# A change to a kernel

A Trainium2 kernel in Tile for eight cores. Each change is traced through the code before it is run; then its result is given, and at the end why.

## The inputs

From the reference program:

~~~python
kernel_name = 'mk_adaln_d1_jaxref_r8_0b6c38'
~~~

The reference program's inputs, by name, type and shape, before any split over the cores:

~~~text
L0_attn_x: bfloat16 [8, 512, 256]
L0_attn_W_Q: bfloat16 [16, 128, 256]
L0_attn_W_K: bfloat16 [16, 128, 256]
L0_attn_W_V: bfloat16 [16, 128, 256]
L0_attn_W_O: bfloat16 [16, 256, 128]
L0_ffn_Wg: bfloat16 [256, 8]
L0_ffn_bg: bfloat16 [8]
L0_ffn_Wgate: bfloat16 [6, 256, 128]
L0_ffn_bgate: bfloat16 [6, 128]
L0_ffn_Wup: bfloat16 [6, 256, 128]
L0_ffn_bup: bfloat16 [6, 128]
L0_ffn_Wdown: bfloat16 [6, 128, 256]
L0_ffn_bdown: bfloat16 [6, 256]
L0_ffn_Ws_up: bfloat16 [256, 256]
L0_ffn_bs_up: bfloat16 [256]
L0_ffn_Ws_down: bfloat16 [256, 256]
L0_ffn_bs_down: bfloat16 [256]
L0_c: bfloat16 [8, 256]
L0_wmod: bfloat16 [256, 1536]
~~~

## The kernel

This version passes the check below.

~~~python
import math
import concourse.bass as bass
import concourse.tile as tile
from concourse import mybir
from concourse.libnrt import ArmIdentity, get_dma_mask_from_physical
F32 = mybir.dt.float32
BF = mybir.dt.bfloat16
ACT = mybir.ActivationFunctionType
ALU = mybir.AluOpType
AX = mybir.AxisListType
POOL = mybir.EngineType.Pool
NH, DH, D, S = 16, 128, 256, 512
NT = 4
TS = ((0, 1, 2), (3,))
NE, H = 6, 128
SCALE = 1.0 / math.sqrt(DH)
EPS = 1e-5
def input_shard_spec():
    b = ("core_a", "core_b", "hbm")
    return {"L0_attn_x": (b, None, None), "L0_c": (b, None)}
def kernel(tc: tile.TileContext, ins: dict, outs: list) -> None:
    nc = tc.nc
    out = outs[0]
    x = ins["L0_attn_x"]
    with (
        tc.sbuf_pool(name="const", bufs=1) as cst,
        tc.sbuf_pool(name="work", bufs=3) as wk,
        tc.psum_pool(name="ps", bufs=8) as ps,
    ):
        xs = cst.tile([128, NT, D], BF, name="xs")
        rows = cst.tile([14, 128], BF, name="rows")
        wmod = cst.tile([128, 2, 6 * D], BF, name="wmod")
        WT = cst.tile([128, 3, 2, NH, 128], BF, name="WT")
        WoT = cst.tile([128, NH, D], BF, name="WoT")
        wg = cst.tile([128, 2, 8], BF, name="wg")
        bg = cst.tile([128, 8], BF, name="bg")
        wga = cst.tile([128, 2, NE, H], BF, name="wga")
        wup = cst.tile([128, 2, NE, H], BF, name="wup")
        wsu = cst.tile([128, 2, 2 * H], BF, name="wsu")
        wdn = cst.tile([128, NE + 2, D], BF, name="wdn")
        bdn = cst.tile([128, D], BF, name="bdn")
        xr = x[0].rearrange("(t p) d -> p t d", p=128)
        cT = cst.tile([128, 2], BF, name="cT")
        nc.sync.dma_start(out=xs[:, 0:2, :], in_=xr[:, 0:2, :])
        nc.scalar.dma_start(out=xs[:, 2:4, :], in_=xr[:, 2:4, :])
        nc.scalar.dma_start(out=cT[:], in_=ins["L0_c"][0].rearrange("(k p) -> p k", p=128))
        wmr = ins["L0_wmod"].rearrange("(k p) n -> p k n", p=128)
        def load_t(name, a, b):
            w = ins["L0_attn_" + name][a:b].rearrange("h r c -> (h r) c")
            if name == "W_O":
                dst = WoT[:, a:b, :].rearrange("p h d -> p (h d)")[:, None, :]
            else:
                dst = WT[:, ("W_Q", "W_K", "W_V").index(name), :, a:b, :].rearrange("p k h e -> p k (h e)")
            nc.sync.dma_start_transpose(out=dst, in_=w)
        nc.sync.dma_start(out=wmod[:, :, 0:2 * D], in_=wmr[:, :, 0:2 * D])
        for a, b in ((0, 2), (2, 4)):
            for name in ("W_Q", "W_K", "W_V"):
                load_t(name, a, b)
        nc.sync.dma_start(out=wmod[:, :, 2 * D:], in_=wmr[:, :, 2 * D:])
        for a, b in ((4, 8), (8, 16)):
            for name in ("W_Q", "W_K", "W_V"):
                load_t(name, a, b)
        load_t("W_O", 0, 8)
        def load_ffn(i):
            if i == 0:
                nc.sync.dma_start(out=rows[0:6, :], in_=ins["L0_ffn_bgate"][:, :])
                nc.sync.dma_start(out=rows[6:12, :], in_=ins["L0_ffn_bup"][:, :])
                nc.sync.dma_start(out=rows[12:14, :], in_=ins["L0_ffn_bs_up"][:].rearrange("(a b) -> a b", a=2))
                nc.sync.dma_start(out=bdn[0:6, :], in_=ins["L0_ffn_bdown"][:, :])
                nc.sync.dma_start(out=bdn[6:7, :], in_=ins["L0_ffn_bs_down"][None, :])
            elif i == 1:
                nc.sync.dma_start(out=wdn[:, 0:NE], in_=ins["L0_ffn_Wdown"].rearrange("n p d -> p n d"))
                nc.sync.dma_start(out=wdn[:, NE:], in_=ins["L0_ffn_Ws_down"].rearrange("(n p) d -> p n d", p=128))
            elif i == 2:
                nc.sync.dma_start(out=wg[:], in_=ins["L0_ffn_Wg"].rearrange("(k p) n -> p k n", p=128))
                nc.sync.dma_start(out=bg[0:1, :], in_=ins["L0_ffn_bg"][None, :])
                nc.sync.dma_start(out=wsu[:], in_=ins["L0_ffn_Ws_up"].rearrange("(k p) n -> p k n", p=128))
            else:
                k = i - 3
                for w, name in ((wga, "L0_ffn_Wgate"), (wup, "L0_ffn_Wup")):
                    nc.sync.dma_start(out=w[:, k], in_=ins[name].rearrange("n (k p) h -> k p n h", p=128)[k])
        ident = cst.tile([128, 128], BF, name="ident")
        nc.gpsimd.memset(ident[:], 1.0)
        nc.gpsimd.affine_select(ident[:], ident[:], [[1, 128]], ALU.is_equal, 0.0, base=0, channel_multiplier=-1)
        mhalf = cst.tile([128, NT], F32, name="mhalf")
        nc.gpsimd.memset(mhalf[:], -0.5)
        nc.gpsimd.memset(bdn[:], 0.0)
        nc.gpsimd.memset(bg[:], 0.0)
        ones = cst.tile([128, 128], BF, name="ones")
        nc.vector.memset(ones[:], 1.0)
        shift = cst.tile([128, 1], F32, name="shift")
        nc.vector.memset(shift[:], -18.0)
        V = cst.tile([128, NT, NH, 130], BF, name="V")
        sel = cst.tile([128, NE, 128], BF, name="sel")
        def ln_stats(src, tiles, name, side=lambda i: None):
            n = len(tiles)
            st = wk.tile([128, n, 6], F32, name="st" + name, tag="st")
            mv = wk.tile([128, n, 2], F32, name="mv" + name, tag="mv")
            rs = wk.tile([128, n], F32, name="rs" + name, tag="rs")
            for i, t in enumerate(tiles):
                nc.vector.bn_stats(st[:, i, :], src[:, t, :])
                side(i)
            for i in range(n):
                nc.vector.bn_aggr(mv[:, i, :], st[:, i, :])
            side(n)
            nc.vector.tensor_scalar(rs[:], mv[:, :, 1], EPS, None, ALU.add)
            nc.gpsimd.tensor_tensor(rs[:], rs[:], mhalf[:, 0:n], ALU.pow)
            return mv, rs
        def ln_apply(src, tiles, dst_bf, stats):
            mv, rs = stats
            for i, t in enumerate(tiles):
                nc.vector.tensor_scalar(dst_bf[:, i, :], src[:, t, :], mv[:, i, 0:1], rs[:, i:i + 1],
                                        ALU.subtract, ALU.mult)
        sc_e = cst.tile([128, 2], F32, name="sc_e")
        sc_r = cst.tile([128, 2], F32, name="sc_r")
        sc_f = cst.tile([128, 2], F32, name="sc_f")
        scT = cst.tile([128, 2, 3], BF, name="scT")
        mod = cst.tile([128, 12], F32, name="mod")
        diag = cst.tile([128, 4, 128], BF, name="diag")
        gab = [cst.tile([128, D], BF, name=f"gab{i}") for i in range(2)]
        gb = gab[1]
        rt = cst.tile([128, 14], F32, name="rt")
        def silu_c(i):
            if i == 0:
                nc.vector.tensor_scalar(sc_e[:], sc_e[:], 1.0, None, ALU.add)
            elif i == 1:
                nc.vector.reciprocal(sc_r[:], sc_e[:])
            else:
                nc.vector.tensor_tensor(scT[:, :, 0], cT[:], sc_r[:], ALU.mult)
        def mod_h():
            m_ps = ps.tile([128, 4], F32, name="m_psh", tag="b")
            for j in range(4):
                for k in range(2):
                    nc.tensor.matmul(m_ps[:, j:j + 1], wmod[:, k, j * 128:(j + 1) * 128], scT[:, k, 0:1],
                                     start=(k == 0), stop=(k == 1 and j < 2))
                if j >= 2:
                    nc.tensor.matmul(m_ps[:, j:j + 1], ones[0:1, :], ones[0:1, 0:1], start=False, stop=True)
            nc.vector.tensor_copy(mod[:, 0:4], m_ps[:])
        def silu_split():
            nc.vector.tensor_tensor(sc_f[:], cT[:], sc_r[:], ALU.mult)
            for i in range(3):
                if i:
                    nc.vector.tensor_copy(scT[:, :, i], sc_f[:])
                if i < 2:
                    nc.vector.tensor_tensor(sc_f[:], sc_f[:], scT[:, :, i], ALU.subtract)
        def mod_rest():
            m_ps = ps.tile([128, 8, 3], F32, name="m_psr", tag="b")
            for j in range(4, 12):
                for k in range(2):
                    c = (j if j < 6 else j + 4 if j < 8 else j - 2) * 128
                    w = wmod[:, k, c:c + 128]
                    nc.tensor.matmul(m_ps[:, j - 4, :], w, scT[:, k, :], start=(k == 0), stop=(k == 1))
            nc.vector.tensor_reduce(mod[:, 4:12], m_ps[:], AX.X, ALU.add)
            sg = cst.tile([128, 4], F32, name="gsign")
            m = mod[:, 4:8]
            nc.vector.tensor_scalar(sg[:], m, 0.0, 2.0, ALU.is_ge, ALU.mult)
            nc.vector.tensor_scalar(sg[:], sg[:], -1.0, None, ALU.add)
            nc.vector.tensor_tensor(m, m, sg[:], ALU.mult)
            nc.vector.tensor_scalar(m, m, 0.25, None, ALU.max)
            nc.vector.tensor_tensor(m, m, sg[:], ALU.mult)
            for k in range(4):
                nc.vector.tensor_scalar(diag[:, k, :], ident[:], mod[:, 4 + k:5 + k], None, ALU.mult)
            nc.vector.tensor_scalar(mod[:, 10:12], mod[:, 10:12], 1.0, None, ALU.add)
        def gate_row(i):
            g_ps = ps.tile([128, D], F32, name=f"g_ps{i}", tag="b")
            nc.tensor.matmul(g_ps[:], ones[:], diag[:, 2 * i:2 * i + 2, :].rearrange("p a b -> p (a b)"),
                             start=True, stop=True)
            nc.vector.tensor_copy(gab[i][:], g_ps[:])
        def bias_cols():
            rt_ps = ps.tile([128, 14], BF, name="rt_ps", tag="b")
            nc.tensor.transpose(rt_ps[:], rows[:], ident[0:14, 0:14])
            nc.vector.tensor_copy(rt[:], rt_ps[:])
        hn = cst.tile([128, NT, D], BF, name="hn")
        hT = cst.tile([128, 2, S], BF, name="hT")
        wdg = wdn
        bdg = bdn
        def LN1_b():
            for hf in range(2):
                c = slice(hf * 256, hf * 256 + 256)
                tps = [ps.tile([128, 256], BF, name=f"tp{k}{hf}", tag="b") for k in range(2)]
                for k in range(2):
                    for i in range(2):
                        nc.tensor.transpose(tps[k][:, i * 128:(i + 1) * 128], hn[:, hf * 2 + i, k * 128:(k + 1) * 128],
                                            ident[:])
                nc.scalar.activation(hT[:, 0, c], tps[0][:], ACT.Identity, bias=mod[:, 0:1], scale=mod[:, 2:3])
                nc.vector.tensor_scalar(hT[:, 1, c], tps[1][:], mod[:, 3:4], mod[:, 1:2], ALU.mult, ALU.add)
        QT = cst.tile([128, NH, S], BF, name="QT")
        KT = cst.tile([128, NH, S], BF, name="KT")
        zT = cst.tile([128, NH, S], BF, name="zT")
        def weights_o(h):
            nc.gpsimd.tensor_tensor(WoT[:, h:h + 2, :], WoT[:, h:h + 2, :],
                                    gab[0][:, None, :].broadcast_to([128, 2, D]), ALU.mult)
        def proj(h):
            for m, dst, eng in ((0, QT, "a"), (1, KT, "a")):
                p_ps = ps.tile([128, S], F32, name=f"qk{h}_{m}", tag="b")
                for k in range(2):
                    nc.tensor.matmul(p_ps[:], WT[:, m, k, h, :], hT[:, k, :], start=(k == 0), stop=(k == 1))
                if eng == "a":
                    nc.scalar.activation(dst[:, h, :], p_ps[:], ACT.Copy)
                else:
                    nc.vector.tensor_copy(dst[:, h, :], p_ps[:])
        def projv(h):
            for t2 in range(2):
                p_ps = ps.tile([128, 2, 2, 128], F32, name=f"v{h}_{t2}", tag="b")
                for i in range(2):
                    t = t2 * 2 + i
                    for k in range(2):
                        nc.tensor.matmul(p_ps[:, i], hT[:, k, t * 128:(t + 1) * 128], WT[:, 2, k, h:h + 2, :],
                                         start=(k == 0), stop=(k == 1))
                nc.vector.tensor_copy(V[:, t2 * 2:t2 * 2 + 2, h:h + 2, 0:128], p_ps[:])
        rls = cst.tile([128, NH, NT], F32, name="rls")
        pts = {}
        zs = {}
        def scores(h, half):
            q0, q1 = TS[half][0] * 128, TS[half][-1] * 128 + 128
            for bi, kts in enumerate(((0,), (1, 2)) if half == 0 else ((0, 1, 2, 3),)):
                n = sum(q1 - max(q0, kt * 128) for kt in kts)
                s_ps = ps.tile([128, n], F32, name=f"s{h}_{half}_{bi}", tag="b")
                P = wk.tile([128, n], BF, name=f"p{h}_{half}_{bi}", tag=f"P{n}_{bi}", bufs=4)
                off, dg = 0, []
                for kt in kts:
                    lo = max(q0, kt * 128)
                    w = q1 - lo
                    nc.tensor.matmul(s_ps[:, off:off + w], KT[:, h, kt * 128:(kt + 1) * 128], QT[:, h, lo:lo + w],
                                     start=True, stop=True)
                    for t in range(lo // 128, q1 // 128):
                        pts[(h, kt, t)] = P[:, off + t * 128 - lo:off + t * 128 - lo + 128]
                    if lo == kt * 128:
                        dg.append(off // 128)
                    off += w
                nc.scalar.activation(P[:], s_ps[:], ACT.Exp, bias=shift[:], scale=SCALE)
                d = P[:].rearrange("p (a b) -> p a b", b=128)[:, dg[0]:dg[-1] + 1:max(1, dg[-1] - dg[0]), :]
                nc.gpsimd.affine_select(d, d, [[0, len(dg)], [1, 128]], ALU.is_ge, 0.0, base=0, channel_multiplier=-1)
        def group(h, half):
            if half == 0:
                return [(h, t) for t in TS[0]], rls[:, h, 0:3], zT[:, h, 0:384]
            return [(h, 3), (h + 1, 3)], rls[:, h:h + 2, 3], zT[:, h:h + 2, 384:512]
        def pv(h, half):
            items, rl, _ = group(h, half)
            n = len(items)
            z_ps = ps.tile([128, n, 130], F32, name=f"z{h}_{half}", tag="b")
            for i, (g, t) in enumerate(items):
                for kt in range(t + 1):
                    nc.tensor.matmul(z_ps[:, i, 0:129], pts.pop((g, kt, t)), V[:, kt, g, 0:129], start=(kt == 0),
                                     stop=(kt == t))
            nc.vector.reciprocal(rl, z_ps[:, :, 128])
            z = wk.tile([128, n, 128], BF, name=f"zz{h}_{half}", tag=f"zz{half}", bufs=3)
            nc.vector.tensor_tensor(z[:], z_ps[:, :, 0:128], rl[:, :, None].broadcast_to([128, n, 128]), ALU.mult)
            if half == 0:
                nc.sync.dma_start_transpose(out=zT[:, h, 0:384].rearrange("p (a b) -> p a b", b=128),
                                            in_=z[:].rearrange("p a b -> p (a b)"))
            else:
                zs[(h, half)] = z
        def ztrans(h):
            items, _, dst = group(h, 1)
            t_ps = ps.tile([128, 2, 128], BF, name=f"zt{h}", tag="b")
            z = zs.pop((h, 1))
            for i in range(2):
                nc.tensor.transpose(t_ps[:, i, :], z[:, i, :], ident[:])
            if h < 12:
                nc.vector.tensor_copy(dst, t_ps[:])
            else:
                nc.scalar.activation(dst, t_ps[:], ACT.Copy)
        acc = {}
        def wout(h, half):
            if h == 0:
                for t in TS[half][0::2]:
                    n = min(2, TS[half][-1] + 1 - t)
                    a = ps.tile([128, n, D], F32, name=f"o{t}", tag="b")
                    for i in range(n):
                        acc[t + i] = a[:, i, :], i == 0
            for t in TS[half]:
                a, first = acc[t]
                nc.tensor.matmul(a, zT[:, h, t * 128:(t + 1) * 128], WoT[:, h, :],
                                 start=(h == 0 and first), stop=(h == NH - 1), skip_group_check=True)
            if h == NH - 1:
                for t in TS[half]:
                    nc.vector.tensor_tensor(x2[:, t, :], acc[t][0], xs[:, t, :], ALU.add)
        x2 = cst.tile([128, NT, D], F32, name="x2")
        TN = [len(t) for t in TS]
        ws = [cst.tile([128, TN[i], 8], BF, name=f"w{i}") for i in range(2)]
        for i in range(2):
            nc.vector.memset(ws[i][:], 1.0)
        h2T_ = [cst.tile([128, 2, TN[i] * 128], BF, name=f"h2T{i}") for i in range(2)]
        hid_ = [cst.tile([128, NE + 2, TN[i] * 128], BF, name=f"hid{i}") for i in range(2)]
        wT_ = [cst.tile([128, TN[i] * 128], BF, name=f"wT{i}") for i in range(2)]
        st2 = {}
        rtr = {}
        def ln2_stats(half, side=lambda i: None):
            st2[half] = ln_stats(x2, TS[half], f"2{half}", side)
        def ln2_norm(half):
            hn2 = wk.tile([128, TN[half], D], BF, name=f"hn2_{half}", tag=f"hn2{half}", bufs=1)
            ln_apply(x2, TS[half], hn2, st2[half])
            st2[half] = hn2
        def ln2_a(half):
            ln2_stats(half)
            ln2_norm(half)
        def ln2_b(half):
            hn2, h2T = st2[half], h2T_[half]
            tps = []
            for k in range(2):
                tp = ps.tile([128, TN[half] * 128], BF, name=f"tp2{half}_{k}", tag="b")
                tps.append(tp)
                for i in range(TN[half]):
                    nc.tensor.transpose(tp[:, i * 128:(i + 1) * 128], hn2[:, i, k * 128:(k + 1) * 128], ident[:])
            nc.scalar.activation(h2T[:, 0, :], tps[0][:], ACT.Identity, bias=mod[:, 8:9], scale=mod[:, 10:11])
            nc.vector.tensor_scalar(h2T[:, 1, :], tps[1][:], mod[:, 11:12], mod[:, 9:10], ALU.mult, ALU.add)
        def router_a(half):
            h2T, n = h2T_[half], TN[half]
            gt_ps = ps.tile([128, n, 8], F32, name=f"gt{half}", tag="b")
            for i in range(n):
                for k in range(2):
                    nc.tensor.matmul(gt_ps[:, i, :], h2T[:, k, i * 128:(i + 1) * 128], wg[:, k, :],
                                     start=(k == 0), stop=False)
                nc.tensor.matmul(gt_ps[:, i, :], ones[:], bg[:], start=False, stop=True)
            gl = wk.tile([128, n, 8], F32, name=f"gl{half}", tag=f"gl{half}", bufs=1)
            srt = wk.tile([128, n, 8], F32, name=f"srt{half}", tag=f"srt{half}", bufs=1)
            msk = wk.tile([128, n, 8], F32, name=f"msk{half}", tag=f"msk{half}", bufs=1)
            sm = wk.tile([128, n], F32, name=f"sm{half}", tag=f"sm{half}", bufs=1)
            for i in range(n):
                nc.vector.max(srt[:, i, :], gt_ps[:, i, :])
            nc.vector.tensor_tensor(gl[:], gt_ps[:], srt[:, :, 0:1].broadcast_to([128, n, 8]), ALU.subtract)
            nc.scalar.activation(gl[:], gl[:], ACT.Tanh, scale=0.5)
            nc.vector.tensor_tensor(msk[:], gt_ps[:], srt[:, :, 5:6].broadcast_to([128, n, 8]), ALU.is_ge)
            rtr[half] = gl, msk, sm
        def router_c(half):
            gl, msk, sm = rtr[half]
            nc.vector.scalar_tensor_tensor(msk[:], gl[:], 1.0, msk[:], ALU.add, ALU.mult)
            nc.vector.tensor_scalar(gl[:], gl[:], -1.0, 1.0, ALU.mult, ALU.add)
            nc.vector.reciprocal(gl[:], gl[:])
        def router_d(half):
            for i in range(3):
                router_e(half, i)
        def router_e(half, i):
            gl, msk, sm = rtr[half]
            if i == 0:
                nc.vector.tensor_tensor(gl[:], msk[:], gl[:], ALU.mult)
            if i == 1:
                nc.vector.tensor_reduce(sm[:], gl[:], AX.X, ALU.add)
            if i < 2:
                return
            nc.vector.reciprocal(sm[:], sm[:])
            nc.vector.tensor_tensor(ws[half][:, :, 0:6], gl[:, :, 0:6],
                                    sm[:, :, None].broadcast_to([128, TN[half], 6]), ALU.mult)
        def router_b(half):
            w_ps = ps.tile([8, TN[half] * 128], BF, name=f"wps{half}", tag="b")
            for i in range(TN[half]):
                nc.tensor.transpose(w_ps[:, i * 128:(i + 1) * 128], ws[half][:, i, :], ident[:])
            nc.scalar.activation(wT_[half][0:8, :], w_ps[:], ACT.Copy)
        y = hn
        gus = {}
        def gu_mm(half, n):
            hid, h2T, N = hid_[half], h2T_[half], TN[half] * 128
            if half == 0:
                gu = [ps.tile([128, N], F32, name=f"gu{half}_{n}_{j}", tag="b")[:] for j in range(2)]
            else:
                t = ps.tile([128, 2, N], F32, name=f"gu{half}_{n}", tag="b")
                gu = [t[:, 0], t[:, 1]]
            for j in range(2):
                for k in range(2):
                    w = (wga, wup)[j][:, k, n, :] if n < NE else wsu[:, k, j * 128:(j + 1) * 128]
                    nc.tensor.matmul(gu[j], w, h2T[:, k, :], start=(k == 0), stop=(k == 1))
            if n < NE:
                sg = wk.tile([128, N], BF, name=f"sg{half}_{n}", tag=f"sg{half}", bufs=2)
                nc.scalar.activation(sg[:], gu[0], ACT.Silu, bias=rt[:, n:n + 1])
                gus[(half, n)] = gu, sg
            else:
                for j in range(2):
                    nc.scalar.activation(hid[:, NE + j, :], gu[j], ACT.Silu, bias=rt[:, 12 + j:13 + j])
        def gu_dve(half, n):
            if n < NE:
                gu, sg = gus.pop((half, n))
                nc.vector.scalar_tensor_tensor(hid_[half][:, n, :], gu[1], rt[:, 6 + n:7 + n], sg[:], ALU.add, ALU.mult)
        def ffn_gu(half, n):
            gu_mm(half, n)
            gu_dve(half, n)
        def ffn_w(half, n):
            m, N = (1, 3)[half], TN[half] * 128
            wb = ps.tile([128, m, N], F32, name=f"wb{half}_{n}", tag="b")
            for j in range(m):
                nc.tensor.matmul(wb[:, j], sel[:, n + j, :], wT_[half][:], start=True, stop=True)
            wbs = wk.tile([128, m, N], BF, name=f"wbs{half}_{n}", tag="wbs", bufs=3)
            nc.scalar.activation(wbs[:], wb[:], ACT.Copy)
            h = hid_[half][:, n:n + m, :]
            nc.vector.tensor_tensor(h, h, wbs[:], ALU.mult)
        def ffn_down(half, i):
            hid, wT, t = hid_[half], wT_[half], TS[half][i]
            y_ps = ps.tile([128, D], F32, name=f"y{half}_{i}", tag="b")
            order = [NE, NE + 1] + list(range(NE))
            for n in order:
                nc.tensor.matmul(y_ps[:], hid[:, n, i * 128:(i + 1) * 128], wdg[:, n, :], start=(n == NE), stop=False)
            nc.tensor.matmul(y_ps[:], wT[:, i * 128:(i + 1) * 128], bdg[:], start=False, stop=True)
            nc.vector.tensor_tensor(y[:, t, :], y_ps[:], x2[:, t, :], ALU.add)
        def last_tile(p, what):
            if "s" in what:
                scores(2 * p, 1)
                scores(2 * p + 1, 1)
            if "v" in what:
                pv(2 * p - 2, 1)
            if "z" in what and p >= 2:
                ztrans(2 * p - 4)
            for g in (2 * p - 10, 2 * p - 9) if "o" in what else ():
                wout(g, 1)
        def row_check():
            ok = wk.tile([128, 2, NH * NT], BF, name="ok", tag="ok", bufs=1)
            r = rls[:].rearrange("p a b -> p (a b)")
            nc.gpsimd.tensor_scalar(ok[:, 0], r, 1e-22, None, ALU.is_ge)
            nc.gpsimd.tensor_scalar(ok[:, 1], r, 1e22, None, ALU.is_le)
            return ok
        def row_total(ok):
            c_ps = ps.tile([1, 2 * NH * NT], F32, name="c_ps", tag="b")
            nc.tensor.matmul(c_ps[:], ones[:, 0:1], ok[:].rearrange("p a b -> p (a b)"), start=True, stop=True)
            flag = cst.tile([1, 1], mybir.dt.int32, name="flag")
            with nc.allow_low_precision("an exact integer count"):
                nc.vector.tensor_reduce(flag[:], c_ps[:], AX.X, ALU.add)
            return flag
        def safe_attention():
            nc.vector.tensor_copy(x2[:], xs[:])
            with tc.For_i(0, NH) as h:
                hs = bass.ds(h, 1)
                for t in range(NT):
                    n = (t + 1) * 128
                    s_ps = ps.tile([128, n], F32, name=f"fs{t}", tag="b")
                    nc.tensor.matmul(s_ps[:], QT[:, hs, t * 128:n], KT[:, hs, 0:n], start=True, stop=True)
                    sm = wk.tile([128, S], F32, name=f"fsm{t}", tag="fsm", bufs=2)
                    nc.scalar.activation(sm[:, 0:n], s_ps[:], ACT.Copy, scale=SCALE)
                    nc.gpsimd.affine_select(sm[:, n - 128:n], sm[:, n - 128:n], [[-1, 128]], ALU.is_ge, -1e9, base=0,
                                            channel_multiplier=1)
                    mx = wk.tile([128, 2], F32, name=f"fmx{t}", tag="fmx", bufs=1)
                    nc.vector.tensor_reduce(mx[:, 0:1], sm[:, 0:n], AX.X, ALU.max)
                    nc.vector.tensor_scalar(sm[:, 0:n], sm[:, 0:n], mx[:, 0:1], None, ALU.subtract)
                    nc.scalar.activation(sm[:, 0:n], sm[:, 0:n], ACT.Exp, accum_out=mx[:, 1:2])
                    nc.vector.reciprocal(mx[:, 1:2], mx[:, 1:2])
                    P = wk.tile([128, S], BF, name=f"fp{t}", tag="P512_0", bufs=4)
                    nc.vector.tensor_scalar(P[:, 0:n], sm[:, 0:n], mx[:, 1:2], None, ALU.mult)
                    t_ps = ps.tile([128, n], BF, name=f"ft{t}", tag="b")
                    for kt in range(t + 1):
                        nc.tensor.transpose(t_ps[:, kt * 128:(kt + 1) * 128], P[:, kt * 128:(kt + 1) * 128], ident[:])
                    PT = wk.tile([128, S], BF, name=f"fpt{t}", tag="P512_0", bufs=4)
                    nc.vector.tensor_copy(PT[:, 0:n], t_ps[:])
                    z_ps = ps.tile([128, 128], F32, name=f"fz{t}", tag="b")
                    for kt in range(t + 1):
                        nc.tensor.matmul(z_ps[:], V[:, kt, hs, 0:128], PT[:, kt * 128:(kt + 1) * 128],
                                         start=(kt == 0), stop=(kt == t))
                    nc.vector.tensor_copy(zT[:, hs, t * 128:n], z_ps[:])
                    o_ps = ps.tile([128, D], F32, name=f"fo{t}", tag="b")
                    nc.tensor.matmul(o_ps[:], zT[:, hs, t * 128:n], WoT[:, hs, :], start=True, stop=True)
                    nc.vector.tensor_tensor(x2[:, t, :], x2[:, t, :], o_ps[:], ALU.add)
        def redo():
            safe_attention()
            for half in range(2):
                ln2_a(half)
                ln2_b(half)
                if half == 0:
                    router_a(0)
                    router_c(0)
                    router_d(0)
                    router_b(0)
                    for n in range(4):
                        ffn_gu(0, n)
        def prep_ffn(n):
            if n < NE + 2:
                nc.gpsimd.tensor_tensor(wdg[:, n], wdn[:, n], gb[:], ALU.mult)
            else:
                nc.gpsimd.tensor_tensor(bdg[:], bdn[:], gb[:], ALU.mult)
        gath = cst.tile([128, 7, NT, D], BF, name="gath")
        def warm(name, n, cols=256):
            d_ps = ps.tile([128, cols], F32, name="warm" + name, tag="b")
            for i in range(n):
                nc.tensor.matmul(d_ps[:].rearrange("p (a b) -> p a b", b=128), ones[:],
                                 ones[:, None, :].broadcast_to([128, cols // 128, 128]), start=True, stop=True)
        def at(f, h, *a):
            if 0 <= h < NH:
                f(h, *a)
        nc.gpsimd.memset(V[:, :, 0:2, 128:130], 1.0)
        ALL = {mybir.EngineType.PE, POOL, mybir.EngineType.SP, mybir.EngineType.DVE, mybir.EngineType.Activation}
        with tc.manual_schedule(engines=ALL):
            nc.scalar.activation(sc_e[:], cT[:], ACT.Exp, scale=-1.0)
            st1 = [ln_stats(xs, (0, 1), "1a"), ln_stats(xs, (2, 3), "1b", lambda i: silu_c(i))]
            ln_apply(xs, (0, 1), hn, st1[0])
            warm("a", 21)
            mod_h()
            ln_apply(xs, (2, 3), hn[:, 2:4, :], st1[1])
            warm("b", 3)
            LN1_b()
            nc.gpsimd.memset(V[:, :, 2:NH, 128:130], 1.0)
            warm("d", 3)
            silu_split()
        with tc.manual_schedule(engines={mybir.EngineType.PE, POOL, mybir.EngineType.SP}):
            proj(0)
            projv(0)
            proj(1)
            wouts = {h: (h - 6,) for h in range(6, 10)} | {10: (4, 5), 11: (6, 7), 12: (8, 9)}
            wouts |= {h: (h - 3,) for h in range(13, 16)} | {17: (13,), 18: (14,), 19: (15,)}
            for h in range(NH + 4):
                if 4 <= h < 8 or 9 <= h < 13:
                    weights_o(2 * (h - 4 - h // 9))
                at(scores, h, 0)
                if h % 2 == 1:
                    at(projv, h + 1)
                at(pv, h - 1, 0)
                at(proj, h + 2)
                for g in wouts.get(h, ()):
                    wout(g, 0)
                if h == 0:
                    mod_rest()
                if h == 2:
                    gate_row(0)
                if h == 4:
                    load_t("W_O", 8, 16)
                if 5 <= h < 10:
                    load_ffn(h - 5)
                if h == 1:
                    nc.gpsimd.memset(sel[:], 1.0)
                if h == 3:
                    for w in wT_:
                        nc.gpsimd.memset(w[:], 0.0)
                if h == 2:
                    nc.gpsimd.affine_select(sel[:], sel[:], [[1, NE], [0, 128]], ALU.is_equal, 0.0, base=0,
                                            channel_multiplier=-1)
                if h == 8:
                    gate_row(1)
                    bias_cols()
                if 9 <= h < 18:
                    prep_ffn(h - 9)
                if h >= NH - 1:
                    last_tile(h - NH + 1, "s" if h < NH else "sv" if h == NH else "svz")
        with tc.manual_schedule(engines={mybir.EngineType.PE, POOL, mybir.EngineType.DVE, mybir.EngineType.Activation}):
            last_tile(5, "svzo")
            last_tile(6, "s")
            ln2_stats(0)
            last_tile(6, "vzo")
            last_tile(7, "s")
            ln2_norm(0)
            last_tile(7, "vzo")
            ln2_b(0)
            nc.scalar.activation(sc_e[:], h2T_[0][:, 0, 0:2], ACT.Silu)
            last_tile(8, "v")
            wout(6, 1)
            wout(7, 1)
            wout(8, 1)
            wout(9, 1)
            last_tile(8, "z")
            router_a(0)
            wout(10, 1)
            wout(11, 1)
            gu_mm(0, 0)
            last_tile(9, "z")
            gu_mm(0, 1)
            ok = row_check()
            wout(12, 1)
            wout(13, 1)
            router_c(0)
            gu_dve(0, 0)
            wout(14, 1)
            wout(15, 1)
            router_e(0, 0)
            ln2_stats(1, lambda i: router_e(0, i + 1))
            nc.gpsimd.memset(gath[:, :, 0, 0], 0.0)
            gu_mm(0, 2)
            gu_dve(0, 1)
            warm("e", 1)
            router_b(0)
            flag = row_total(ok)
            gu_mm(0, 3)
            ln2_norm(1)
            gu_dve(0, 2)
            warm("f", 1)
            ln2_b(1)
            gu_dve(0, 3)
            warm("g", 8)
        total = nc.values_load(flag[0:1, 0:1], min_val=0, max_val=256 * NH * NT,
                               skip_runtime_bounds_check_because="two tests of 128 * NH * NT rows")
        with tc.If(total != 256 * NH * NT, preferred_fallthrough_block=False):
            redo()
        with tc.manual_schedule(engines={mybir.EngineType.PE, POOL, mybir.EngineType.DVE, mybir.EngineType.Activation}):
            gu_mm(1, 0)
            router_a(1)
            gu_dve(1, 0)
            gu_mm(0, 4)
            ffn_w(0, 0)
            router_c(1)
            gu_dve(0, 4)
            router_d(1)
            gu_mm(0, 5)
            ffn_w(0, 1)
            gu_dve(0, 5)
            gu_mm(0, 6)
            ffn_w(0, 2)
            ffn_w(0, 3)
            ffn_gu(1, 1)
            router_b(1)
            ffn_w(0, 4)
            ffn_gu(1, 2)
            ffn_w(0, 5)
            ffn_gu(1, 3)
            ffn_gu(1, 4)
            ffn_down(0, 0)
            ffn_gu(1, 5)
            ffn_w(1, 0)
            ffn_gu(1, 6)
            ffn_down(0, 1)
            ffn_w(1, 3)
            ffn_down(0, 2)
            ffn_down(1, 0)
        arms = [ArmIdentity(k, n=128) for k in range(128)]
        by_logical = {a.logical: a.pa for a in arms}
        pieces = [(0, 1), (1, 2), (2, 3), (3, 4)]
        with tc.collective(replica_groups=[list(range(8))], shared_outs=[gath[:]], sems=len(pieces)) as cc:
            for arm in tc.SwitchCoreId([POOL, mybir.EngineType.SP], n=128):
                r = arm.logical % 8
                base = arm.logical - r
                dst = by_logical[base]
                for (t0, t1), recv in zip(pieces, cc.sems):
                    if r == 0:
                        inc = sum(bin(get_dma_mask_from_physical(by_logical[base + k].phys, dst.phys)).count("1")
                                  for k in range(1, 8))
                        cc.wait_entry_barrier(synchronizes=[gath[:, :, t0:t1, :]])
                        cc.wait_inc(recv, inc, acquire=[gath[:, :, t0:t1, :]])
                        nc.sync.dma_start(out=out[0, t0 * 128:t1 * 128].rearrange("(t p) d -> p t d", p=128),
                                          in_=y[:, t0:t1, :])
                        for t in range(t0, t1):
                            nc.sync.dma_start(out=out[1:8, t * 128:(t + 1) * 128].rearrange("r p d -> p r d"),
                                              in_=gath[:, :, t, :])
                    else:
                        cc.remote_dma(gath[:, r - 1, t0:t1, :], y[:, t0:t1, :], remote_sem=recv, pid=dst.pnc,
                                      routing_id=dst.rid,
                                      dma_engine_mask=get_dma_mask_from_physical(arm.pa.phys, dst.phys))
~~~

## The check

Each version is built for the chip and then run in the instruction-level simulator with its race detector on. The run must end, and the outputs must be finite and agree with the reference within bounds. A version can fail by a data race, a semaphore race, a deadlock, NaN or inf, wrong values, a read of memory that it has not written, or a refusal by the build. The simulator fills memory that was never written with NaN and refuses most reads of bytes that still belong to an earlier tile. Tile gives a tile its slot at its first write; tiles of one tag take their slots in the order in which the code first writes them, while other ready work may be reordered; a deadlock over slots is found when the kernel is built. The race detector takes semaphore waits and drains, with what follows from them, as order. Queue order serves between TensorE's matmuls and transposes, except in the row-tile case below; on another engine it does not order a compute instruction's write after an earlier compute instruction's read, whatever the distance. It also counts as data races, when nothing orders them, two engines on one PSUM bank and 32-partition quadrant, reads included; two matmuls from different row tiles of one tiling mode into one bank and quadrant; and two Pool instructions in which different Q7 cores both read or both write the same 16 partitions, the cores being counted from each operand's start partition. A wait on an engine's compute instruction covers its earlier compute instructions. Most reads of SBUF or PSUM bytes last written under another tensor's name are refused, padding included.

## Change 1, to the kernel above

~~~diff
--- before.py
+++ after.py
@@ -349,24 +349,30 @@
             nc.scalar.activation(wT_[half][0:8, :], w_ps[:], ACT.Copy)
         y = hn
         gus = {}
-        def gu_mm(half, n):
-            hid, h2T, N = hid_[half], h2T_[half], TN[half] * 128
-            if half == 0:
-                gu = [ps.tile([128, N], F32, name=f"gu{half}_{n}_{j}", tag="b")[:] for j in range(2)]
-            else:
-                t = ps.tile([128, 2, N], F32, name=f"gu{half}_{n}", tag="b")
-                gu = [t[:, 0], t[:, 1]]
+        def gu_pe(half, n):
+            h2T, N = h2T_[half], TN[half] * 128
+            if (half, n) not in gus:
+                if half == 0:
+                    gus[(half, n)] = [ps.tile([128, N], F32, name=f"gu{half}_{n}_{j}", tag="b")[:] for j in range(2)]
+                else:
+                    t = ps.tile([128, 2, N], F32, name=f"gu{half}_{n}", tag="b")
+                    gus[(half, n)] = [t[:, 0], t[:, 1]]
             for j in range(2):
                 for k in range(2):
                     w = (wga, wup)[j][:, k, n, :] if n < NE else wsu[:, k, j * 128:(j + 1) * 128]
-                    nc.tensor.matmul(gu[j], w, h2T[:, k, :], start=(k == 0), stop=(k == 1))
+                    nc.tensor.matmul(gus[(half, n)][j], w, h2T[:, k, :], start=(k == 0), stop=(k == 1))
+        def gu_act(half, n):
+            hid, gu = hid_[half], gus[(half, n)]
             if n < NE:
-                sg = wk.tile([128, N], BF, name=f"sg{half}_{n}", tag=f"sg{half}", bufs=2)
+                sg = wk.tile([128, TN[half] * 128], BF, name=f"sg{half}_{n}", tag=f"sg{half}", bufs=2)
                 nc.scalar.activation(sg[:], gu[0], ACT.Silu, bias=rt[:, n:n + 1])
                 gus[(half, n)] = gu, sg
             else:
                 for j in range(2):
                     nc.scalar.activation(hid[:, NE + j, :], gu[j], ACT.Silu, bias=rt[:, 12 + j:13 + j])
+        def gu_mm(half, n):
+            gu_pe(half, n)
+            gu_act(half, n)
         def gu_dve(half, n):
             if n < NE:
                 gu, sg = gus.pop((half, n))
@@ -416,14 +422,16 @@
             return flag
         def safe_attention():
             nc.vector.tensor_copy(x2[:], xs[:])
+            fs, fz, fo = (ps.tile([128, n], F32, name="f" + c, tag="b") for c, n in zip("szo", (S, 128, D)))
+            ft = ps.tile([128, S], BF, name="ft", tag="b")
             with tc.For_i(0, NH) as h:
                 hs = bass.ds(h, 1)
                 for t in range(NT):
                     n = (t + 1) * 128
-                    s_ps = ps.tile([128, n], F32, name=f"fs{t}", tag="b")
-                    nc.tensor.matmul(s_ps[:], QT[:, hs, t * 128:n], KT[:, hs, 0:n], start=True, stop=True)
+                    s_ps, t_ps, z_ps, o_ps = fs[:, 0:n], ft[:, 0:n], fz, fo
+                    nc.tensor.matmul(s_ps, QT[:, hs, t * 128:n], KT[:, hs, 0:n], start=True, stop=True)
                     sm = wk.tile([128, S], F32, name=f"fsm{t}", tag="fsm", bufs=2)
-                    nc.scalar.activation(sm[:, 0:n], s_ps[:], ACT.Copy, scale=SCALE)
+                    nc.scalar.activation(sm[:, 0:n], s_ps, ACT.Copy, scale=SCALE)
                     nc.gpsimd.affine_select(sm[:, n - 128:n], sm[:, n - 128:n], [[-1, 128]], ALU.is_ge, -1e9, base=0,
                                             channel_multiplier=1)
                     mx = wk.tile([128, 2], F32, name=f"fmx{t}", tag="fmx", bufs=1)
@@ -433,17 +441,14 @@
                     nc.vector.reciprocal(mx[:, 1:2], mx[:, 1:2])
                     P = wk.tile([128, S], BF, name=f"fp{t}", tag="P512_0", bufs=4)
                     nc.vector.tensor_scalar(P[:, 0:n], sm[:, 0:n], mx[:, 1:2], None, ALU.mult)
-                    t_ps = ps.tile([128, n], BF, name=f"ft{t}", tag="b")
                     for kt in range(t + 1):
                         nc.tensor.transpose(t_ps[:, kt * 128:(kt + 1) * 128], P[:, kt * 128:(kt + 1) * 128], ident[:])
                     PT = wk.tile([128, S], BF, name=f"fpt{t}", tag="P512_0", bufs=4)
-                    nc.vector.tensor_copy(PT[:, 0:n], t_ps[:])
-                    z_ps = ps.tile([128, 128], F32, name=f"fz{t}", tag="b")
+                    nc.vector.tensor_copy(PT[:, 0:n], t_ps)
                     for kt in range(t + 1):
                         nc.tensor.matmul(z_ps[:], V[:, kt, hs, 0:128], PT[:, kt * 128:(kt + 1) * 128],
                                          start=(kt == 0), stop=(kt == t))
                     nc.vector.tensor_copy(zT[:, hs, t * 128:n], z_ps[:])
-                    o_ps = ps.tile([128, D], F32, name=f"fo{t}", tag="b")
                     nc.tensor.matmul(o_ps[:], zT[:, hs, t * 128:n], WoT[:, hs, :], start=True, stop=True)
                     nc.vector.tensor_tensor(x2[:, t, :], x2[:, t, :], o_ps[:], ALU.add)
         def redo():
@@ -457,7 +462,9 @@
                     router_d(0)
                     router_b(0)
                     for n in range(4):
+                        gus.pop((0, n), None)
                         ffn_gu(0, n)
+                    gu_pe(0, 4)
         def prep_ffn(n):
             if n < NE + 2:
                 nc.gpsimd.tensor_tensor(wdg[:, n], wdn[:, n], gb[:], ALU.mult)
@@ -490,11 +497,10 @@
             proj(0)
             projv(0)
             proj(1)
+            wos = {5: 0, 7: 2, 8: 4, 9: 6, 10: 8, 11: 10, 13: 12, 14: 14}
             wouts = {h: (h - 6,) for h in range(6, 10)} | {10: (4, 5), 11: (6, 7), 12: (8, 9)}
             wouts |= {h: (h - 3,) for h in range(13, 16)} | {17: (13,), 18: (14,), 19: (15,)}
             for h in range(NH + 4):
-                if 4 <= h < 8 or 9 <= h < 13:
-                    weights_o(2 * (h - 4 - h // 9))
                 at(scores, h, 0)
                 if h % 2 == 1:
                     at(projv, h + 1)
@@ -502,6 +508,8 @@
                 at(proj, h + 2)
                 for g in wouts.get(h, ()):
                     wout(g, 0)
+                if h in wos:
+                    weights_o(wos[h])
                 if h == 0:
                     mod_rest()
                 if h == 2:
@@ -512,8 +520,8 @@
                     load_ffn(h - 5)
                 if h == 1:
                     nc.gpsimd.memset(sel[:], 1.0)
-                if h == 3:
-                    for w in wT_:
+                if h == 3 or h == 4:
+                    for w in wT_[h - 3:h - 2]:
                         nc.gpsimd.memset(w[:], 0.0)
                 if h == 2:
                     nc.gpsimd.affine_select(sel[:], sel[:], [[1, NE], [0, 128]], ALU.is_equal, 0.0, base=0,
@@ -533,11 +541,11 @@
             last_tile(7, "s")
             ln2_norm(0)
             last_tile(7, "vzo")
-            ln2_b(0)
-            nc.scalar.activation(sc_e[:], h2T_[0][:, 0, 0:2], ACT.Silu)
             last_tile(8, "v")
             wout(6, 1)
             wout(7, 1)
+            ln2_b(0)
+            nc.scalar.activation(sc_e[:], h2T_[0][:, 0, 0:2], ACT.Silu)
             wout(8, 1)
             wout(9, 1)
             last_tile(8, "z")
@@ -559,16 +567,14 @@
             nc.gpsimd.memset(gath[:, :, 0, 0], 0.0)
             gu_mm(0, 2)
             gu_dve(0, 1)
-            warm("e", 1)
-            router_b(0)
             flag = row_total(ok)
             gu_mm(0, 3)
             ln2_norm(1)
             gu_dve(0, 2)
-            warm("f", 1)
+            router_b(0)
             ln2_b(1)
             gu_dve(0, 3)
-            warm("g", 8)
+            gu_pe(0, 4)
         total = nc.values_load(flag[0:1, 0:1], min_val=0, max_val=256 * NH * NT,
                                skip_runtime_bounds_check_because="two tests of 128 * NH * NT rows")
         with tc.If(total != 256 * NH * NT, preferred_fallthrough_block=False):
@@ -577,7 +583,7 @@
             gu_mm(1, 0)
             router_a(1)
             gu_dve(1, 0)
-            gu_mm(0, 4)
+            gu_act(0, 4)
             ffn_w(0, 0)
             router_c(1)
             gu_dve(0, 4)
~~~

### Trace

1. Hunks in order.
 - `gu_mm` is split into `gu_pe` (PSUM tag "b", two one-bank tiles for half 0, one for half 1, stored in `gus`) and `gu_act` (tag `sg{half}`).
 - `safe_attention` hoists `fs`, `fz`, `fo`, `ft` (tag "b") above the `For_i`.
 - `redo` adds `gus.pop((0, n), None)` and `gu_pe(0, 4)`.
 - `weights_o` moves to the table `wos`, after `wout` in the trip.
 - The memset of `wT_` is spread over h=3 and h=4.
 - `ln2_b(0)` and the Silu preload move below `wout(7, 1)`.
 - `router_b(0)` moves below `gu_dve(0, 2)`; warms e, f, g go; `gu_pe(0, 4)` is placed before the `If`.
 - After the `If`, `gu_mm(0, 4)` becomes `gu_act(0, 4)`.

2. Split of `gu_mm`: is a name lost? `N` is no longer set in `gu_act`, but `sg` is now shaped `[128, TN[half] * 128]`, the same 384 or 128. `hid, gu = hid_[half], gus[(half, n)]` reads the list left by `gu_pe`. For n<6 the entry becomes `gu, sg`, which `gu_dve` unpacks and pops. For n=6 the list stays in `gus`; nobody asks for (0,6) or (1,6) again. Shapes: 384 fp32 are 1536 bytes, one bank. For half 1 the two groups share a bank one after the other: j=0 finishes before j=1 starts, so the bits cleared by the second start hurt nothing.

3. Trip through `gus` at trace time. Before the `If`, n=0..3 are each made by `gu_mm` and popped by `gu_dve`; (0,4) is left as a list. In `redo`, `gus.pop((0, n), None)` finds nothing for 0..3, `ffn_gu(0, n)` makes fresh tiles and pops them, and `gu_pe(0, 4)` finds the key and writes the same tiles again. After the `If`, `gu_act(0, 4)` finds a list, not a tuple. The Python path closes.

4. Can the values of (0,4) be stale on the redo path? `redo` runs `ln2_b(0)` anew, writing `h2T_[0]`, before its `gu_pe(0, 4)`. Its first matmul has `start=(k == 0)`, so the Trainium skill's PSUM rule applies: the bits clear and the data is overwritten. On the untaken path the first write stands. Both paths leave both tiles written under the same names. PE to PE on one bank is queue order, with no row tiles in use (K=128). The rewrite of `h2T_[0]` after PE's earlier reads is an ordinary tracked dependency.

5. Does the first `gu_pe(0, 4)` have its inputs? `wga[:, k]` and `wup[:, k]` come from `load_ffn(3)` and `load_ffn(4)` at h=8 and 9; `h2T_[0]` from `ln2_b(0)`. It reads neither `rt` nor `sg`. Fine.

6. PSUM slots before the `If`, eight in all. Around the change the first writes run: gu0_1 (2), gu0_2 (2), `c_ps` (1), gu0_3 (2), `wps0` (1), tp21 (2), gu0_4 (2). `gu_dve(0, 1)` precedes `c_ps` in code, so at gu0_3 the live set is gu0_2, `c_ps`, gu0_3 = 5. Then `gu_dve(0, 2)` frees two; `wps0` and tp21 bring c_ps + 2 + 1 + 2 = 6 at most. gu0_4 makes 8 even if nothing among them is freed yet. No reader among these depends on gu0_4, whose own readers come after the `If`. No cycle.

7. Slots inside `redo` with gu0_4 held: 2 + fs, fz, fo, ft = 6, within 8. After the loop, `ln2_b(0)` needs two: 8 even if the four were still held, and the four have no access after the loop, so `gt`, `wps`, gu pairs and the half-1 tp pair can follow. A ring order of slots would matter, but slots come from a free pool: the `o{t}` accumulators live through many score tiles in the passing part of the schedule.

8. Hoisted tiles, first written inside the `For_i`: does any trip read bytes of another tile? t=0: `s_ps = fs[:, 0:128]`, matmul start=True writes exactly 128 columns, ACT reads 128. t=3: 512 written, 512 read. `ft[:, 0:n]`: transposes for kt=0..t write n columns, then the copy reads n. `fz` and `fo` are written whole before each read. So every read follows a write of the same trip under the same name, and h=1..15 repeat it. The overwrite at t+1 after the DVE or ACT read at t is a tracked dependency; across h the default back edge drains all engines. `t_ps` and `s_ps` are now APs and are passed without `[:]`; slicing an AP again is legal. The generator unpacks three tiles of 512, 128 and 256 fp32, each at most 2 KiB; `ft` is bf16 like its transpose input. How the builder places a slot first taken in an inner scope is not printed, so it decides nothing here.

9. `weights_o` against `wout`. Scaled pairs: h=5 heads 0,1; 7: 2,3; 8: 4,5; 9: 6,7; 10: 8,9; 11: 10,11; 13: 12,13; 14: 14,15. Readers: wout 0 at h=6, 1 at 7, 2 at 8, 3 at 9, 4 and 5 at 10, 6 and 7 at 11, 8 and 9 at 12, 10 at 13, 11 at 14, 12 at 15, 13 at 17, 14 at 18, 15 at 19. Since the scaling now comes after the `wout` of its trip, trips must be strictly earlier: 7<8, 8<10, 9<11, 10<12, 11<13, 13<15, 14<18 hold. All 16 heads are scaled once. `load_t("W_O", 8, 16)` at h=4 precedes the scaling at h=10; `gate_row(0)` at h=2 precedes h=5. No unscaled read.

10. `wT_[h - 3:h - 2]`: h=3 gives index 0, h=4 index 1. Both are cleared before `router_b` writes rows 0..7, so `ffn_w` and `ffn_down` read 128 written partitions.

11. Moved `ln2_b(0)`: its first reader is `router_a(0)`, still later, and the Silu preload follows it directly. `last_tile(8, "v")` needs the scores of 14 and 15, issued by `last_tile(7, "s")`. `wout(6, 1)` and `wout(7, 1)` need `ztrans(6)` from `last_tile(5, ...)`. Slots: o3, z14, two tp and one zt stay at 5.

12. Moved `router_b(0)`: `ws[0]` is finished by `router_e(0, 2)`, run by `side(1)` in `ln2_stats(1, ...)`, earlier. `wT_[0]` is first used by `ffn_w(0, 0)` after the `If`. `flag` needs only `ok`. The removed warms wrote tiles nobody read.

13. After the `If`: gu0_4 (2), gu1_0 (1), `gt1` (1), then `wb` (1): 5 slots. PE writes other banks while ACT reads gu0_4, and live tiles never share a bank. `sg0` has two buffers and the earlier ones are consumed by `gu_dve(0, 3)`. `ffn_w(0, 0)` needs `hid` row 0 only.

14. Weighing: no fault found. The riskiest new access is the read of gu0_4 by `gu_act(0, 4)` across the `If`, closed by `if (half, n) not in gus:` together with `gu_pe(0, 4)` at the end of the half-0 part of `redo`. Residual doubt lies in the hoisted tiles whose first write is inside the loop. The forecast is a pass.

Verdict before the run: it passes the check (chance of passing: 86 in 100).

### Result

The version passed the check.

## Why change 1 passed

A near version deadlocked:

~~~text
concourse.bass_interp.DeadlockException: Deadlock detected!
Tile fs0_1395 (needed by I-1383, BassTileLoopBlock from kernel.py::425) is waiting for a slot of tag 'b' of pool 'ps' (bufs=8); only 2 of that tag's slots are held (by gu0_4_0_1367, gu0_4_1_1368), but this control-flow block can't start until as many are free as its body uses.
If the tiles on a line above must be live at the same time, raise bufs= for their tag or give some of them another tag.
Core 0, ins I-1506, InstBNStats from kernel.py::101 deadlocked waiting for instruction I-1418, InstTensorTensor from kernel.py::454 to complete in instruction I-1506
[cut]
~~~

From that version to this one:

~~~diff
--- before.py
+++ after.py
@@ -423,12 +423,14 @@
         def safe_attention():
             nc.vector.tensor_copy(x2[:], xs[:])
+            fs, fz, fo = (ps.tile([128, n], F32, name="f" + c, tag="b") for c, n in zip("szo", (S, 128, D)))
+            ft = ps.tile([128, S], BF, name="ft", tag="b")
             with tc.For_i(0, NH) as h:
                 hs = bass.ds(h, 1)
                 for t in range(NT):
                     n = (t + 1) * 128
-                    s_ps = ps.tile([128, n], F32, name=f"fs{t}", tag="b")
-                    nc.tensor.matmul(s_ps[:], QT[:, hs, t * 128:n], KT[:, hs, 0:n], start=True, stop=True)
+                    s_ps, t_ps, z_ps, o_ps = fs[:, 0:n], ft[:, 0:n], fz, fo
+                    nc.tensor.matmul(s_ps, QT[:, hs, t * 128:n], KT[:, hs, 0:n], start=True, stop=True)
                     sm = wk.tile([128, S], F32, name=f"fsm{t}", tag="fsm", bufs=2)
-                    nc.scalar.activation(sm[:, 0:n], s_ps[:], ACT.Copy, scale=SCALE)
+                    nc.scalar.activation(sm[:, 0:n], s_ps, ACT.Copy, scale=SCALE)
                     nc.gpsimd.affine_select(sm[:, n - 128:n], sm[:, n - 128:n], [[-1, 128]], ALU.is_ge, -1e9, base=0,
                                             channel_multiplier=1)
@@ -440,15 +442,12 @@
                     P = wk.tile([128, S], BF, name=f"fp{t}", tag="P512_0", bufs=4)
                     nc.vector.tensor_scalar(P[:, 0:n], sm[:, 0:n], mx[:, 1:2], None, ALU.mult)
-                    t_ps = ps.tile([128, n], BF, name=f"ft{t}", tag="b")
                     for kt in range(t + 1):
                         nc.tensor.transpose(t_ps[:, kt * 128:(kt + 1) * 128], P[:, kt * 128:(kt + 1) * 128], ident[:])
                     PT = wk.tile([128, S], BF, name=f"fpt{t}", tag="P512_0", bufs=4)
-                    nc.vector.tensor_copy(PT[:, 0:n], t_ps[:])
-                    z_ps = ps.tile([128, 128], F32, name=f"fz{t}", tag="b")
+                    nc.vector.tensor_copy(PT[:, 0:n], t_ps)
                     for kt in range(t + 1):
                         nc.tensor.matmul(z_ps[:], V[:, kt, hs, 0:128], PT[:, kt * 128:(kt + 1) * 128],
                                          start=(kt == 0), stop=(kt == t))
                     nc.vector.tensor_copy(zT[:, hs, t * 128:n], z_ps[:])
-                    o_ps = ps.tile([128, D], F32, name=f"fo{t}", tag="b")
                     nc.tensor.matmul(o_ps[:], zT[:, hs, t * 128:n], WoT[:, hs, :], start=True, stop=True)
                     nc.vector.tensor_tensor(x2[:, t, :], x2[:, t, :], o_ps[:], ALU.add)
~~~

The riskiest place is the `For_i` in `safe_attention`, entered while gu0_4's two PSUM banks are held. `gu_pe(0, 4)` fills them before the `If`, `redo` rewrites them after the loop, and `gu_act(0, 4)` and `gu_dve(0, 4)` read them after the `If`, so they cannot be released before the loop.

The deciding rule is in the message: the block "can't start until as many are free as its body uses". With bufs=8 and two slots held, six are free. In the near version each of four unrolled `t` trips made its own `fs`, `ft`, `fz` and `fo` tile, 16 tiles in the body. The need is not printed, but it was above six (and at most eight, since the kernel before the change passed with the same loop body and bufs=8), so `BassTileLoopBlock` waited on `fs0` for ever. The InstBNStats waiting on an InstTensorTensor is likely `ln2_stats` after the loop waiting for the loop's `x2` add.

Here `fs, fz, fo = (ps.tile(...` and `ft = ps.tile([128, S], BF, name="ft", tag="b")` make four tiles serve all trips. Two plus four is six, within eight. Reuse stays correct because every trip writes `fs[:, 0:n]`, `ft[:, 0:n]`, `fz` and `fo` before reading them, and Tile orders the rewrites.

The kernel before the change also had per-trip tiles; there `gu_mm(0, 4)` came after the `If`, so gu0_4 held nothing across it.

On a chip. No chip run of this version is shown, and a pass in the simulator leaves that open.

The trace in hindsight. The forecast was right. Step 7 decided it, with gu0_4's 2 plus four hoisted tiles, 6 of 8. It argued from tiles live together and did not have the rule that a loop block waits for its body's whole need, so it did not see that the hoist itself is the safeguard. Step 11 is false in one detail: the first reader of `h2T_[0]` after `ln2_b(0)` is the Silu preload, `nc.scalar.activation(sc_e[:], h2T_[0][:, 0, 0:2], ACT.Silu)`, and not `router_a(0)`; the preload also stands after `ln2_b(0)`, so its conclusion holds. Step 8 left open a slot "first taken in an inner scope", a builder point that is not printed; the pass settles that this build accepts it. The residual doubt in step 14 closes likewise.

To carry over. When a change keeps tiles of a tag live across a Tile loop or `If` whose body does not use them, compare the slots left free with what the whole body uses of that tag, not only with the tiles live at one moment. Tiles made anew in each unrolled trip can raise that use, up to the tag's bufs; tiles made once and shared by the trips keep it to their own number.
